# A change to a kernel

A Trainium2 kernel in Tile for eight cores. Each change is traced through the code before it is run; then its result is given, and at the end why.

## The reference

~~~python
import numpy as np
import jax
import jax.numpy as jnp
def _softmax(x, axis=-1):
    return jax.nn.softmax(x, axis=axis)
def _gelu(x):
    return jax.nn.gelu(x, approximate=True)
def _silu(x):
    return jax.nn.silu(x)
def _sigmoid(x):
    return jax.nn.sigmoid(x)
def _layernorm(x, axis=-1, eps=1e-05):
    m = jnp.mean(x, axis=axis, keepdims=True)
    v = jnp.var(x, axis=axis, keepdims=True)
    return (x - m) / jnp.sqrt(v + eps)
def _scatter_add(tgt, idx, src, axis=0):
    return tgt.at[idx].add(src)
def _segment_sum(src, seg, n):
    return jax.ops.segment_sum(src, seg, n)
kernel_name = 'mk_rec_standalone_d1_rec_r8_a2f685'
def setup_float32(seed: int=0):
    np.random.seed(seed)
    _w = jnp.asarray
    def _rec_inputs():
        import jax
        import jax.numpy as jnp
        _rk = jax.random.key(0)
        r_entity_idxs = jax.random.bernoulli(jax.random.fold_in(_rk, 1), 0.5, (1024, 12500)).astype(jnp.float32)
        return r_entity_idxs
    r_entity_idxs = _rec_inputs()
    def _L0_rec_setup():
        import jax, jax.numpy as jnp
        import numpy as np
        BATCH = 256
        N_ENTITIES = 12500
        LATENT = 128
        key = jax.random.key(0)
        k1, k2 = jax.random.split(key)
        entity_idxs = jax.random.randint(k1, (BATCH, N_ENTITIES), 0, 2).astype(jnp.float32)
        W = jax.random.normal(k2, (LATENT, N_ENTITIES), dtype=jnp.float32) * (1.0 / np.sqrt(N_ENTITIES))
        return {'entity_idxs': entity_idxs, 'W': W}
    _L0_rec_all = _L0_rec_setup()
    _L0_rec_in = {k: v for k, v in _L0_rec_all.items() if k in ('W',)}
    del _L0_rec_all
    return {'r_entity_idxs': r_entity_idxs, 'L0_rec_W': _L0_rec_in['W']}
def reference_float32(r_entity_idxs, L0_rec_W):
    import jax
    import jax.numpy as jnp
    def _L0_rec_ref(entity_idxs, W):
        import jax, jax.numpy as jnp
        import numpy as np
        BATCH = 256
        N_ENTITIES = 12500
        LATENT = 128
        entities = jnp.einsum('be,le->bl', entity_idxs, W)
        s = jnp.sum(entity_idxs, axis=1)
        s_safe = jnp.where(s != 0, s, 1.0)
        scale = jnp.where(s != 0, 1.0 / s_safe, 1.0)
        return entities * scale[:, None]
    y = _L0_rec_ref(r_entity_idxs, L0_rec_W)
    return y
_drawn_inputs = setup_float32
def setup_float32(seed=0):
    import zlib
    import numpy as np
    out = dict(_drawn_inputs(seed))
    spreads = {}
    factors = {}
    for name, (base, spread) in spreads.items():
        noise = np.random.default_rng([zlib.crc32(name.encode()), seed]).standard_normal(out[name].shape)
        drawn = base * np.exp(spread * noise) if base else spread * noise
        out[name] = jnp.asarray(drawn.astype(out[name].dtype))
    for name, factor in factors.items():
        out[name] = (out[name] * factor).astype(out[name].dtype)
    return out
def setup_inputs():
    return {k: jnp.asarray(v).astype(jnp.bfloat16) for k, v in setup_float32(0).items()}
def reference(**inputs):
    out = reference_float32(**{k: v.astype(jnp.float32) for k, v in inputs.items()})
    return jax.tree.map(lambda v: v.astype(jnp.bfloat16), out)
~~~

## The kernel

This version passes the check below.

~~~python
import concourse.bass as bass
from concourse import mybir
from concourse.libnrt import ArmIdentity
from concourse.masks import make_identity
from concourse.replica_groups import get_dma_mask_from_physical
BF = mybir.dt.bfloat16
F32 = mybir.dt.float32
U32 = mybir.dt.uint32
ALU = mybir.AluOpType
P = 128
E = 12500
CE = 1536
G = CE // 4
NB = 8
CB = G // 64
REM0 = 8 * CE
REM = E - REM0
LOADS = [(0, 4), (4, 8), (12, 4), (16, 4), (20, 4), (24, 4), (28, 4)]
POOL = {3: (2, 3)}
SETS = ((1, 0, 2, 5), (3, 4), (6, 7))
FIRST = (0, 4, 6)
REDUCER = {0: 1, 1: 2, 2: 7, 3: 4, 4: 5}
BLOCK = {r: k for k, r in REDUCER.items()}
LEFT = {0: (2, 5), 1: (1, 0), 2: (3, 4), 3: (6, 7)}
LEFT_OF = {k: r for r, ks in LEFT.items() for k in ks}
OWN = [k for k in range(NB) if k not in REDUCER]
HL = 64
GROUPS = [list(range(8))]
PE_, ACT_, POOL_, SP_, DVE_ = (
    mybir.EngineType.PE,
    mybir.EngineType.Activation,
    mybir.EngineType.Pool,
    mybir.EngineType.SP,
    mybir.EngineType.DVE,
)
def input_shard_spec():
    return {}
def kernel(tc, ins, outs):
    nc = tc.nc
    x, w, out = ins["r_entity_idxs"], ins["L0_rec_W"], outs[0]
    phys_of = {a.logical: a.pa for a in (ArmIdentity(k, n=128) for k in range(128))}
    def mask(src, dst):
        return get_dma_mask_from_physical(phys_of[src].phys, phys_of[dst].phys)
    def units(dst, ranks):
        return sum(mask(dst - dst % 8 + q, dst).bit_count() for q in ranks)
    with (
        tc.tile_pool(name="sb", bufs=1) as sb,
        tc.tile_pool(name="ps", bufs=1, space=bass.MemoryType.PSUM) as ps,
        tc.manual_schedule(engines={PE_, ACT_, DVE_, POOL_, SP_}),
    ):
        ident = sb.tile([P, P], BF, name="ident")
        wst = sb.tile([P, 4, G], BF, name="wst")
        wtr = sb.tile([P, CB, P], U32, name="wtr")
        wt1 = sb.tile([P, CB, 2, 129], BF, name="wt1")
        xst = [
            sb.tile([P, n, G], BF, name=f"xst{h0}") for h0, n in LOADS
        ]
        def staged(k):
            for t, (h0, n) in zip(xst, LOADS):
                if h0 <= 4 * k < h0 + n:
                    return t[:].rearrange("p (h u) e -> p u h e", h=4)[:, k - h0 // 4]
        xtr = [sb.tile([P, CB, P], U32, name=f"xtr{k}") for k in range(NB)]
        xl = sb.tile([P, 2, 256], BF, name="xl")
        wl = sb.tile([P, 256], BF, name="wl")
        xlt = sb.tile([P, 2, 2 * P], BF, name="xlt")
        wlt = sb.tile([P, 2, 129], BF, name="wlt")
        part = [sb.tile([P, 130], BF, name=f"part{k}") for k in range(NB)]
        recv1 = sb.tile([P, 9, 130], BF, name="recv1")
        recv2 = sb.tile([P, len(OWN) - 1, 9, 130], BF, name="recv2")
        r7 = sb.tile([P, 2, 9, HL], BF, name="r7")
        gotl = sb.tile([P, 2, 130], BF, name="gotl")
        s7 = sb.tile([P, 9], F32, name="s7")
        y = [sb.tile([P, len(b), P], BF, name=f"yq{q}") for q, b in enumerate(SETS)]
        y1 = sb.tile([P, P], BF, name="y1")
        pairs = sb.tile([P, 3, P], BF, name="pairs")
        gate = sb.tile([P, 2], U32, name="gate")
        small = sb.tile([P, 4, 2, 4], F32, name="small")
        part = [p[:] for p in part]
        for j, k in enumerate(OWN[:-1]):
            part[k] = recv2[:, j, 7, :]
        nc.vector.memset(wt1[:, :, :, 128:129], 1.0)
        nc.vector.memset(wlt[:, :, 128:129], 1.0)
        IH = ("i h", "h i", "h i")
        def place(k):
            return next((q, b.index(k)) for q, b in enumerate(SETS) if k in b)
        def rows(k, cols):
            q, t = place(k)
            n = len(SETS[q])
            v = x[FIRST[q] * P : (FIRST[q] + n) * P, cols]
            return v.rearrange(f"({IH[q]} t) e -> t i h e", h=4, t=n)[t]
        def load_piece(eng, r, k, j, h):
            eng.dma_start(
                out=xst[j][:, 4 * k + h - LOADS[j][0], :],
                in_=rows(k, slice(r * CE, (r + 1) * CE))[:, h, :].rearrange(
                    "i (g e) -> g i e", g=4
                ),
            )
        def load(eng, r, dst, src, groups=range(4)):
            for g in groups:
                c = r * CE + g * G
                eng.dma_start(
                    out=dst[32 * g : 32 * g + 32, :, :],
                    in_=src(slice(c, c + G)),
                )
        def load_block(eng, r, j, groups=range(4)):
            load(eng, r, xst[j][:], lambda c: rows(LOADS[j][0] // 4, c), groups)
        def load_left(eng, r):
            cols = slice(E - 256, E)
            if r in LEFT:
                q, t = place(LEFT[r][0])
                n = len(SETS[q])
                v = x[FIRST[q] * P : (FIRST[q] + n) * P, cols].rearrange("(p t) e -> p t e", t=n)
                eng.dma_start(out=xl[:], in_=v[:, t : t + 2, :])
            else:
                eng.dma_start(out=xl[0:1, 0, :], in_=x[0:1, cols])
        def pair(cols):
            return x[: 4 * P, cols].rearrange("(i s u) e -> u i s e", s=8, u=2)[0]
        for arm in tc.SwitchCoreId([SP_, POOL_], n=128):
            r = arm.logical % 8
            for h in range(LOADS[0][1]):
                load_piece(nc.gpsimd, r, 0, 0, h)
            n = P if r in LEFT else 1
            nc.gpsimd.dma_start(out=wl[0:n, :], in_=w[0:n, E - 256 : E])
            load(nc.sync, r, wst[:], lambda c: w[:, c].rearrange("(h i) e -> i h e", i=32))
            for j in range(1, len(LOADS) - 3):
                h0, n = LOADS[j]
                if n == 8:
                    load(nc.sync, r, xst[j][:], pair)
                else:
                    load_block(nc.sync, r, j, [g for g in range(4) if g not in POOL.get(j, ())])
                if n == 8:
                    load_left(nc.sync, r)
            for k, h in ((5, 0), (5, 1), (5, 2), (6, 1), (6, 3), (7, 0), (7, 2)):
                load_piece(nc.sync, r, k, k - 1, h)
        make_identity(nc, ident[:])
        def turn(dst, src, c0, c1):
            nc.vector.transpose(
                out=dst[:, :, c0:c1, :],
                in_=src[:, :, 64 * c0 : 64 * c1].bitcast(U32),
            )
        for c in range(0, CB, 2):
            turn(wtr[:].rearrange("p c (h i) -> p h c i", h=4), wst[:], c, c + 2)
            nc.scalar.copy(
                out=wt1[:, c : c + 2, :, 0:128].rearrange("p c t l -> p c l t"),
                in_=wtr[:, c : c + 2, :].bitcast(BF).rearrange("p c (l t) -> p c l t", t=2),
            )
        def keep_busy(acc, n):
            for _ in range(n):
                nc.tensor.matmul(
                    acc[:],
                    lhsT=wtr[:, CB - 1, 0:64].bitcast(BF),
                    rhs=wtr[:, CB - 2 : CB, :].bitcast(BF).rearrange("p c e -> p (c e)"),
                    start=True,
                    stop=True,
                )
        def evac(dst, acc):
            nc.scalar.copy(out=dst[:, 0:128], in_=acc[:, 0:128])
            nc.scalar.copy(out=dst.bitcast(F32)[:, 64:65], in_=acc[:, 128:129])
        def turns(k, sizes=(4,), cuts=((0, CB),)):
            t, h, dst = staged(k), 0, xtr[k][:].rearrange(f"p c ({IH[place(k)[0]]}) -> p h c i", h=4)
            for q, n in enumerate(sizes):
                for c0, c1 in cuts if q == len(sizes) - 1 else [(0, CB)]:
                    turn(dst[:, h : h + n], t[:, h : h + n, :], c0, c1)
                h += n
        def product(k, acc, l0=0, l1=129, cols=range(CB)):
            xb = xtr[k][:].bitcast(BF).rearrange("p c (b t) -> p c t b", t=2)
            for c in cols:
                for t in range(2):
                    nc.tensor.matmul(
                        acc[:, 0 : l1 - l0],
                        lhsT=xb[:, c, t, :],
                        rhs=wt1[:, c, t, l0:l1],
                        start=(c == 0 and t == 0),
                        stop=(c == CB - 1 and t == 1),
                    )
        sizes = [128, REM - 128]
        accr = ps.tile([P, 512], F32, name="accr")
        accl = ps.tile([P, 512], F32, name="accl")
        tp = accl[:].bitcast(BF).rearrange("p (q j e) -> p q j e", q=2, j=4)
        def left_turn():
            o = 256 - REM
            wp = accr[:, 384:512].bitcast(BF).rearrange("p (q e) -> p q e", q=2)
            for q, sz in enumerate(sizes):
                c = slice(o + q * P, o + q * P + sz)
                nc.tensor.transpose(wp[0:sz, q, :], wl[:, c], ident[:])
                for t in range(2):
                    nc.tensor.transpose(tp[0:sz, q, t, :], xl[:, t, c], ident[:])
            for q, sz in enumerate(sizes):
                nc.scalar.copy(out=wlt[0:sz, q, 0:128], in_=wp[0:sz, q, :])
                nc.scalar.copy(
                    out=xlt[0:sz, q, :], in_=tp[0:sz, q, 0:2, :].rearrange("p a e -> p (a e)")
                )
        def left(r):
            dsts = [accr[:, 129 * i : 129 * i + 129] for i in range(2)]
            for t, k in enumerate(LEFT[r]):
                for q, sz in enumerate(sizes):
                    nc.tensor.matmul(
                        dsts[t],
                        lhsT=xlt[0:sz, q, t * P : t * P + P],
                        rhs=wlt[0:sz, q, :],
                        start=q == 0,
                        stop=q == 1,
                    )
            for t, k in enumerate(LEFT[r]):
                src = dsts[t]
                if k == 7:
                    nc.scalar.copy(out=s7[:, 8:9], in_=src[:, 128:129])
                    for b in range(2):
                        nc.scalar.copy(out=r7[:, b, 8, :], in_=src[:, HL * b : HL * b + HL])
                elif k == 5:
                    evac(recv2[:, 0, 8, :], src)
                else:
                    evac(gotl[:, t, :], src)
        def fold(acc, srcs, n=P, start=False):
            for j, s in enumerate(srcs):
                nc.tensor.matmul(
                    acc[:, 0:n],
                    lhsT=ident[:],
                    rhs=s,
                    start=start and j == 0,
                    stop=j == len(srcs) - 1,
                    skip_group_check=True,
                )
        def sums(got):
            return got.bitcast(F32)[..., 64]
        def divisor(sm, parts):
            nc.vector.reduce_sum(out=sm[:, :, 0], in_=parts, axis=mybir.AxisListType.X)
            nc.vector.scalar_tensor_tensor(
                out=sm[:, :, 1],
                in0=sm[:, :, 0],
                scalar=0.0,
                in1=sm[:, :, 0],
                op0=ALU.is_equal,
                op1=ALU.add,
            )
            nc.vector.reciprocal(out=sm[:, :, 2], in_=sm[:, :, 1])
        with tc.collective(
            replica_groups=GROUPS, shared_outs=[recv1[:], recv2[:], r7[:], s7[:], y[0][:], y[1][:]], sems=7
        ) as cc:
            s1, s3a, s3b, s6near, s6far, s7a, s7b = cc.sems
            sent = [0] * 128
            def push(me, to, dst, src, sem):
                pa = phys_of[to]
                m = mask(me, to)
                sent[me] += m.bit_count()
                cc.remote_dma(
                    dst,
                    src,
                    remote_sem=sem,
                    local_sem=s6far,
                    dma_engine_mask=m,
                    pid=pa.pnc,
                    routing_id=pa.rid,
                )
            turns_of = [ps.tile([P, 512], F32, name=f"acct{j}") for j in range(2)]
            acc = [
                ps.tile([P, 512], F32, name=f"acc{k}") if k in OWN else turns_of[k % 2]
                for k in range(NB)
            ]
            acc7 = [ps.tile([P, 512], F32, name="acc7b"), acc[NB - 1]]
            def row_block(k):
                if k:
                    turns(k, (2, 2) if k == 5 else (4,))
                else:
                    turns(k, (1, 1, 1, 1), ((0, CB // 2), (CB // 2, CB)))
                product(k, acc[k])
                evac(part[k], acc[k])
            def to_reducer(me, k):
                r = REDUCER[k]
                if me % 8 == r:
                    nc.gpsimd.tensor_copy(recv1[:, r, :], part[k])
                else:
                    push(me, me - me % 8 + r, recv1[:, me % 8, :], part[k], s1)
            def peers(r):
                return [q for q in range(8) if q != r]
            keep_busy(acc[NB - 1], 4)
            row_block(0)
            row_block(1)
            for arm in tc.SwitchCoreId([POOL_], n=128):
                for j, groups in POOL.items():
                    load_block(nc.gpsimd, arm.logical % 8, j, groups)
                for k, h in ((5, 3), (6, 0), (6, 2), (7, 1), (7, 3)):
                    if k == 6 and h == 0:
                        nc.gpsimd.tensor_copy(gate[:], xtr[1][:, 0, 0:2])
                    load_piece(nc.gpsimd, arm.logical % 8, k, k - 1, h)
            for k in (2, 3, 4):
                turns(k)
            turns(5, (2, 2))
            turns(6, (2, 2), ((0, CB // 2), (CB // 2, CB)))
            turn7, t7 = xtr[7][:].rearrange(f"p c ({IH[place(7)[0]]}) -> p h c i", h=4), staged(7)
            for h0, h1, c0, c1 in (
                (0, 2, 0, CB),
                (2, 3, 0, 2),
                (3, 4, 0, 2),
                (2, 4, 2, 4),
                (2, 4, 4, CB),
            ):
                turn(turn7[:, h0:h1], t7[:, h0:h1, :], c0, c1)
            def last_block():
                product(7, acc7[1], HL, 129, range(2))
                product(7, acc7[0], 0, HL, range(2))
                product(7, acc7[1], HL, 129, range(2, CB))
                product(7, acc7[0], 0, HL, range(2, CB))
                nc.scalar.copy(out=s7[:, 7:8], in_=acc7[1][:, HL : HL + 1])
            def y_of(k):
                q, t = place(k)
                return y[q][:, t, :]
            def store(eng, q):
                eng.dma_start(
                    out=out[FIRST[q] * P : (FIRST[q] + len(SETS[q])) * P, :].rearrange(
                        "(p t) l -> p t l", p=P
                    ),
                    in_=y[q][:],
                )
            for arm in tc.SwitchCoreId([PE_, ACT_, DVE_, POOL_, SP_], n=128):
                me, r = arm.logical, arm.logical % 8
                base = me - r
                if r in LEFT:
                    left_turn()
                for k in (2, 3, 4, 5, 6):
                    product(k, acc[k])
                    evac(part[k], acc[k])
                    if k == 3 and r in LEFT:
                        left(r)
                if r:
                    last_block()
                    for b in (1, 0):
                        nc.scalar.copy(out=r7[:, b, 7, :], in_=acc7[b][:, 0:HL])
                if r in LEFT:
                    for t, k in enumerate(LEFT[r]):
                        if k in REDUCER:
                            push(me, base + REDUCER[k], recv1[:, 8, :], gotl[:, t, :], s1)
                        elif k == 6:
                            push(me, base, recv2[:, 1, 8, :], gotl[:, t, :], s6near)
                        elif k == 7:
                            push(me, base, s7[:, 8:9], s7[:, 8:9], s6near)
                            for b in range(2):
                                push(me, base, r7[:, b, 8, :], r7[:, b, 8, :], s6near)
                if not r:
                    nc.gpsimd.tensor_copy(gate[:].bitcast(BF)[:, 0:2], part[4][:, 0:2])
                for k in (4, 3, 0, 1, 2, 5, 6):
                    if k in REDUCER:
                        to_reducer(me, k)
                    elif r:
                        sem = s1 if k < 6 else s6far if r > 3 else s6near
                        push(me, base, recv2[:, OWN.index(k), r - 1, :], part[k], sem)
                if r:
                    push(me, base, s7[:, r - 1 : r], s7[:, 7:8], s7a)
                    for b in (1, 0):
                        push(me, base, r7[:, b, r - 1, :], r7[:, b, 7, :], s7a if b else s7b)
                if r in REDUCER.values():
                    cc.wait_inc(s1, units(me, peers(r) + [LEFT_OF[BLOCK[r]]]), acquire=[recv1[:]])
                    sm = small[:, 0, 0:1, :]
                    divisor(sm, sums(recv1[:].rearrange("p (n r) e -> p n r e", n=1)))
                    lo, hi = slice(0, HL), slice(HL, P)
                    fold(accr, [recv1[:, j, lo] for j in range(9)], HL, start=True)
                    nc.scalar.mul(y1[:, lo], accr[:, lo], sm[:, 0, 2:3])
                    fold(
                        acc[6], [recv1[:, j, hi] for j in range(9)], HL, start=True
                    )
                    nc.vector.tensor_scalar_mul(y1[:, hi], acc[6][:, 0:HL], sm[:, 0, 2:3])
                    for c in (lo, hi):
                        push(me, base, y_of(BLOCK[r])[:, c], y1[:, c], (s3a, s3b)[place(BLOCK[r])[0]])
                if not r:
                    last_block()
                    got = [recv2[:, 0, 0:7, :]]
                    cc.wait_inc(s1, units(me, peers(0)), acquire=got)
                    nc.vector.tensor_tensor(
                        out=pairs[:],
                        in0=recv2[:, 0, 0:3, 0:128],
                        in1=recv2[:, 0, 3:6, 0:128],
                        op=ALU.add,
                    )
                    fold(acc[5], [recv2[:, 0, j, 0:128] for j in (8, 6)])
                    fold(acc[5], [pairs[:, j, :] for j in range(3)])
                    sm = small[:, 0, 0:1, :]
                    divisor(sm, sums(recv2[:, 0:1]))
                    nc.scalar.mul(y_of(5), acc[5][:, 0:128], sm[:, 0, 2:3])
                    got = recv2[:, 1, :, :]
                    cc.wait_inc(
                        s6far,
                        units(me, [4, 5, 6, 7]) + sent[me],
                        acquire=[got[:, 3:7, :]],
                        block_collective=True,
                    )
                    fold(acc[6], [got[:, j, 0:128] for j in range(3, 7)])
                    near = [got[:, 0:3, :], got[:, 8, :], r7[:, :, 8, :], s7[:, 8:9]]
                    cc.wait_inc(s6near, units(me, [1, 2, 3, 3, 3, 3, 3]), acquire=near)
                    for b in (1, 0):
                        fold(acc7[b], [r7[:, b, 8, :]], HL)
                    fold(acc[6], [got[:, j, 0:128] for j in (8, 0, 1, 2)])
                    sm = small[:, 1, 0:1, :]
                    divisor(sm, sums(recv2[:, 1:2]))
                    nc.scalar.mul(y_of(6), acc[6][:, 0:128], sm[:, 0, 2:3])
                    cc.wait_inc(s7a, 2 * units(me, peers(0)), acquire=[r7[:, 1, 0:7, :], s7[:, 0:7]])
                    fold(acc7[1], [r7[:, 1, j, :] for j in range(7)], HL)
                    sm = small[:, 2, 0:1, :]
                    divisor(sm, s7[:].rearrange("p (n r) -> p n r", n=1))
                    nc.vector.tensor_scalar_mul(y_of(7)[:, HL:P], acc7[1][:, 0:HL], sm[:, 0, 2:3])
                    cc.wait_inc(s7b, units(me, peers(0)), acquire=[r7[:, 0, 0:7, :]])
                    fold(acc7[0], [r7[:, 0, j, :] for j in range(7)], HL)
                    nc.scalar.mul(y_of(7)[:, 0:HL], acc7[0][:, 0:HL], sm[:, 0, 2:3])
                    near = [y_of(k) for k in range(3)]
                    cc.wait_inc(s3a, 2 * units(me, [1, 2, 7]), acquire=near)
                    store(nc.sync, 0)
                    cc.wait_inc(s3b, 2 * units(me, [4, 5]), acquire=[y[1][:]])
                    store(nc.gpsimd, 1)
                    store(nc.scalar, 2)
                if r:
                    cc.wait_inc(s6far, sent[me], block_collective=True)
~~~

## The check

Each version is built for the chip and then run in the instruction-level simulator with its race detector on. The run must end, and the outputs must be finite and agree with the reference within bounds. A version can fail by a data race, a semaphore race, a deadlock, NaN or inf, wrong values, a read of memory that it has not written, or a refusal by the build. The simulator fills memory that was never written with NaN and refuses most reads of bytes that still belong to an earlier tile. Tile gives a tile its slot at its first write; tiles of one tag take their slots in the order in which the code first writes them, while other ready work may be reordered; a deadlock over slots is found when the kernel is built.

## Change 1, to the kernel above

~~~diff
--- before.py
+++ after.py
@@ -322,10 +322,6 @@
                     evac(part[k], acc[k])
                     if k == 3 and r in LEFT:
                         left(r)
-                if r:
-                    last_block()
-                    for b in (1, 0):
-                        nc.scalar.copy(out=r7[:, b, 7, :], in_=acc7[b][:, 0:HL])
                 if r in LEFT:
                     for t, k in enumerate(LEFT[r]):
                         if k in REDUCER:
@@ -344,16 +340,25 @@
                     elif r:
                         sem = s1 if k < 6 else s6far if r > 3 else s6near
                         push(me, base, recv2[:, OWN.index(k), r - 1, :], part[k], sem)
+                lo, hi = slice(0, HL), slice(HL, P)
+                if r in LEFT and r in BLOCK:
+                    cc.wait_inc(s1, units(me, peers(r) + [LEFT_OF[BLOCK[r]]]), acquire=[recv1[:]])
+                    fold(accr, [recv1[:, j, lo] for j in range(9)], HL, start=True)
+                if r:
+                    last_block()
+                    for b in (1, 0):
+                        nc.scalar.copy(out=r7[:, b, 7, :], in_=acc7[b][:, 0:HL])
                 if r:
                     push(me, base, s7[:, r - 1 : r], s7[:, 7:8], s7a)
                     for b in (1, 0):
                         push(me, base, r7[:, b, r - 1, :], r7[:, b, 7, :], s7a if b else s7b)
                 if r in REDUCER.values():
-                    cc.wait_inc(s1, units(me, peers(r) + [LEFT_OF[BLOCK[r]]]), acquire=[recv1[:]])
+                    if r not in LEFT:
+                        cc.wait_inc(s1, units(me, peers(r) + [LEFT_OF[BLOCK[r]]]), acquire=[recv1[:]])
                     sm = small[:, 0, 0:1, :]
                     divisor(sm, sums(recv1[:].rearrange("p (n r) e -> p n r e", n=1)))
-                    lo, hi = slice(0, HL), slice(HL, P)
-                    fold(accr, [recv1[:, j, lo] for j in range(9)], HL, start=True)
+                    if r not in LEFT:
+                        fold(accr, [recv1[:, j, lo] for j in range(9)], HL, start=True)
                     nc.scalar.mul(y1[:, lo], accr[:, lo], sm[:, 0, 2:3])
                     fold(
                         acc[6], [recv1[:, j, hi] for j in range(9)], HL, start=True
~~~

### Trace

1. Hunks in order.
   - Hunk 1 removes `last_block()` and the two ACT copies into `r7[:, b, 7, :]` from their place after the product loop, for `r != 0`. It touches banks `acc7[0]`, `acc7[1]`, and `s7[:, 7:8]`.
   - Hunk 2, first part: after the push loop, defines `lo, hi` for every core. For `r in LEFT and r in BLOCK` it adds the `s1` wait and the `accr` fold, and then places the removed block.
   - Hunk 2, second part: the reducer branch keeps its wait and `accr` fold only for `r not in LEFT`.

2. Which cores change? `LEFT` has keys 0, 1, 2, 3. `BLOCK` is {1:0, 2:1, 7:2, 4:3, 5:4}. The intersection is r = 1 and 2. Reducers 7, 4 and 5 keep the late wait and fold. Core 0 is in `LEFT` but not in `BLOCK`, and keeps its own `last_block()`. Core 3 only has the block moved. Each reducer executes exactly one wait and one `accr` fold, so nothing is doubled or lost.

3. Can the earlier wait close a cycle? Core 1 needs `part[0]` from cores 0, 2, 3, 4, 5, 6, 7, plus the leftover from `LEFT_OF[0]` = 1, itself. Core 2 needs `part[1]` from the other seven, plus the leftover from `LEFT_OF[1]` = 1. Every `to_reducer` push and the leftover push `recv1[:, 8, :]` stand before the new wait. Core 1 thus sends `part[1]` to core 2 before waiting, and core 2 sends `part[0]` to core 1 before waiting. The sources come from `evac(part[k], acc[k])` and `left(r)`, both earlier. Even if the wait stopped every engine of cores 1 and 2, all the increments they owe each other are already issued.

4. Do the later pushes matter to anyone waited on? `s7a` and `s7b` pushes from cores 1 and 2 now follow their `s1` wait. Only core 0 waits on them, and core 0's pushes of `part[0]` and `part[1]` precede all its waits and its `last_block()`. The chain is core 0 pushes, reducers proceed, core 0 receives: no loop.

5. Semaphore counts. On core 1, `s1` receives seven peers' pushes plus its own leftover; `units(me, peers(r) + [LEFT_OF[BLOCK[r]]])` counts precisely those eight entries. On core 2 the second entry for core 1 is counted twice, as core 1 pushes twice there (`part[1]` and `gotl`). Block 5 pushes with `s1` go to `base`, core 0. The wait demands the full total, so no subset satisfies it. `sent[me]` is still read at the end, after every push.

6. Is `recv1` complete at the early fold? Slots 0 to 7 are written by peers and by `nc.gpsimd.tensor_copy(recv1[:, r, :], part[k])`, slot 8 by the leftover push. All are before the wait, which acquires `recv1[:]`; the own-slot copy is an ordinary Pool write before a PE read, which Tile orders. The later `divisor` and the `hi` fold read the same slots, and nobody rewrites them in between.

7. Does `accr` survive from the early fold to `nc.scalar.mul(y1[:, lo], accr[:, lo], ...)`? The eight banks are `accr`, `accl`, two `acct`, `acc5`, `acc6`, `acc7`, `acc7b`. `last_block` writes only `acc7` and `acc7b`. By the PSUM page of the Trainium skill, a first matmul clears written-bits only in its own bank, so `accr` holds. Its group closes at `stop=j == len(srcs) - 1` with j = 8, before `last_block` starts. Prior contents, leftover products in columns 0 to 257, were read by the `evac` calls on ACT in `left(r)`; Tile orders the fold behind those reads.

8. Does moving the block past the pushes create a write under a DMA read? Core 3 now pushes `s7[:, 8:9]` and `r7[:, b, 8, :]` before ACT writes `s7[:, 7:8]` and `r7[:, b, 7, :]`. Columns 7 and 8 are disjoint in both. The pushes reading slot 7 still come after those copies in the code. `part[7]` is not pushed in the loop, since its list ends at 6.

9. Is `last_block` itself still fed? It reads `xtr[7]` and `wt1`, both written above the switch. `acc[6]` is evacuated in the product loop before the `hi` fold restarts it. Names `lo` and `hi` are bound before both uses.

10. Weighing: the riskiest new access is the early PE read of `recv1` on cores 1 and 2. It is closed by the full `s1` count directly above, whose increments all leave their cores before any wait. The engine on which `cc.wait_inc` stalls is not printed, but step 3 holds for any choice. The forecast is a pass.

Verdict before the run: it passes the check (chance of passing: 88 in 100).

### Result

The version passed the check.

## Why change 1 passed

A near version read memory that it had not written, or went out of bounds:

~~~text
concourse.bass_interp.WorkerFailure: Worker process crashed during simulation: 2 (exit code 1)
Worker 2 raised RuntimeError: Attempt to read data for sbuf tensor recv1_133 (id: 34) accessed memory that's uninitialized
~~~

From that version to this one:

~~~diff
--- before.py
+++ after.py
@@ -323,12 +323,4 @@
                     if k == 3 and r in LEFT:
                         left(r)
-                lo, hi = slice(0, HL), slice(HL, P)
-                if r in LEFT and r in BLOCK:
-                    cc.wait_inc(s1, units(me, peers(r) + [LEFT_OF[BLOCK[r]]]), acquire=[recv1[:]])
-                    fold(accr, [recv1[:, j, lo] for j in range(9)], HL, start=True)
-                if r:
-                    last_block()
-                    for b in (1, 0):
-                        nc.scalar.copy(out=r7[:, b, 7, :], in_=acc7[b][:, 0:HL])
                 if r in LEFT:
                     for t, k in enumerate(LEFT[r]):
@@ -349,4 +341,12 @@
                         sem = s1 if k < 6 else s6far if r > 3 else s6near
                         push(me, base, recv2[:, OWN.index(k), r - 1, :], part[k], sem)
+                lo, hi = slice(0, HL), slice(HL, P)
+                if r in LEFT and r in BLOCK:
+                    cc.wait_inc(s1, units(me, peers(r) + [LEFT_OF[BLOCK[r]]]), acquire=[recv1[:]])
+                    fold(accr, [recv1[:, j, lo] for j in range(9)], HL, start=True)
+                if r:
+                    last_block()
+                    for b in (1, 0):
+                        nc.scalar.copy(out=r7[:, b, 7, :], in_=acc7[b][:, 0:HL])
                 if r:
                     push(me, base, s7[:, r - 1 : r], s7[:, 7:8], s7a)
~~~

The riskiest access is the early `fold(accr, [recv1[:, j, lo] for j in range(9)], HL, start=True)` on cores 1 and 2. Eight slots of `recv1` arrive by push and are covered by the `s1` count through `acquire=[recv1[:]]`. The ninth is the core's own slot r. Only `nc.gpsimd.tensor_copy(recv1[:, r, :], part[k])` inside `to_reducer` writes it, and `s1` does not count it.

Tile derives dependencies from code order, so a read is ordered only behind writers placed above it. `cc.wait_inc` by default holds no engine, and its count covers only the announced increments. In the passing version the push loop, with its call of `to_reducer`, stands above the wait and the fold, so PE waits for the Pool copy.

In the near version the wait and fold stood above that loop. The copy was then a later write, free to run only after the read, so the fold met a slot nobody had filled. The message names `recv1` as uninitialized in worker 2. The slot is not printed; likely it is slot 1, and worker 2 likely is core 1. The deciding rule comes from the code and from Tile's ordering by code order.

The full count of eight units entries, and the separate banks of `accr`, `acc7` and `acc7b`, keep the rest sound.

On a chip. No chip run of this version is shown, and a pass in the simulator leaves that open.

The trace in hindsight. The forecast was right. Step 6 decided it: it names the own-slot `nc.gpsimd.tensor_copy(recv1[:, r, :], part[k])` and places it before the fold, which is exactly what the near version lacked. Step 10 goes too far where it calls the early read closed by the `s1` count, which does not cover that slot.

Step 5 is misworded: on core 2 the list names core 1 twice and counts each entry once, and core 0 reads `sent[me]` after its last push but not at its end. The recount agrees: nine slots, eight counted pushes, eight PSUM banks, leftover columns 0 to 257.

The doubt in step 10 over which engine the wait stalls is settled by the tools: a default `cc.wait_inc` holds none, and later accesses of the acquired buffers wait. Step 3 had argued the case for any engine, so it stands.

To carry over. When a read of a gathered buffer is moved earlier, list the writer of every slot, including the core's own local copy, which no remote semaphore counts; that copy must still stand above the read in the code.
